# A change to a kernel

A Trainium2 kernel in raw Bass. Each change is traced through the code before it is run; then its result is given, and at the end why.

## The inputs

The reference program's inputs, by name, type and shape:

~~~text
L0_attn_a_hidden_states: float32 [2, 512, 256]
L0_attn_a_x_proj_w: float32 [48, 256]
L0_attn_a_dt_proj_w: float32 [256, 16]
L0_attn_a_dt_proj_b: float32 [256]
L0_attn_a_A_log: float32 [256, 16]
L0_attn_a_D: float32 [256]
L0_attn_b_gamma: float32 [256]
L0_attn_b_Wq: float32 [256, 2048]
L0_attn_b_Wkv: float32 [256, 256]
L0_attn_b_Wo: float32 [2048, 256]
L0_ffn_gate_w: float32 [16, 256]
L0_ffn_Wg: float32 [16, 256, 128]
L0_ffn_Wu: float32 [16, 256, 128]
L0_ffn_Wd: float32 [16, 128, 256]
L0_ffn_sWg: float32 [256, 256]
L0_ffn_sWu: float32 [256, 256]
L0_ffn_sWd: float32 [256, 256]
L1_attn_a_Wq: float32 [2048, 256]
L1_attn_a_Wk: float32 [512, 256]
L1_attn_a_Wv: float32 [512, 256]
L1_attn_a_Wo: float32 [256, 2048]
L1_attn_b_wq: float32 [256, 2048]
L1_attn_b_wk: float32 [256, 2048]
L1_attn_b_wv: float32 [256, 2048]
L1_attn_b_wo: float32 [2048, 256]
L1_ffn_gate_w: float32 [64, 256]
L1_ffn_w_gate: float32 [64, 256, 176]
L1_ffn_w_up: float32 [64, 256, 176]
L1_ffn_w_down: float32 [64, 176, 256]
L1_ffn_sw_gate: float32 [256, 352]
L1_ffn_sw_up: float32 [256, 352]
L1_ffn_sw_down: float32 [352, 256]
~~~

## The kernel

This version passes the check below. Parts that the changes do not touch are left out, as marked.

~~~python
from contextlib import ExitStack
import concourse.bass as bass
from concourse import mybir
F32 = mybir.dt.float32
BF16 = mybir.dt.bfloat16
F32R = mybir.dt.float32r
ALU = mybir.AluOpType
ACT = mybir.ActivationFunctionType
AX = mybir.AxisListType
P = 128
T, H = 1024, 256
SEQ = 512
NSEQ = T // SEQ
NT, NC = T // P, H // P
EPS = 1e-5
HEADS = 16
# ... lines 17 to 24 left out
GE = P // CAP
# ... lines 26 to 29 left out
    def __init__(self, nc, name, prime=0):
        self.sem = nc.alloc_semaphore(f"{name}_{nc.next_id()}")
        self.prime = prime
def sbuf(nc, name, shape, dtype):
    return nc.sbuf_tensor(f"{name}_{nc.next_id()}", shape, dtype)
def psum(nc, name, shape, dtype):
    return nc.psum_tensor(f"{name}_{nc.next_id()}", shape, dtype)
def wait(eng, count, n, i=0, per=0):
    if isinstance(i, int):
        n += i * per
        if n > 0:
            eng.wait_ge(count.sem, n + count.prime)
    else:
        assert n + count.prime > 0, (count.sem, n)
        eng.wait_ge(count.sem, i * per + (n + count.prime))
# ... lines 45 to 47 left out
def layer_norm(nc, g, gamma=None, again=False, split=False):
    rounds = 2 if again else 1
    stats, moved, rooted, normed, turned, kept_v, kept_a, high = counts = [
# ... lines 51 to 58 left out
    ):
        @block.vector
        def _(dve):
            for r in range(rounds):
# ... lines 63 to 73 left out
                for t in range(NT):
                    dve.tensor_scalar(g.xn[:, t, :], src[:, t, :], mv[:, t, 0:1], rstd[:, t:t + 1],
                                      ALU.subtract, ALU.mult).then_inc(normed.sem, 1)
            for c in range(NC):
                dve.wait_ge(turned.sem, c * NT + NT // 2)
# ... lines 79 to 84 left out
            for j in range(NC * NSEQ if split else 0):
                dve.wait_ge(high.sem, j + 1)
                c, cut = j // NSEQ, slice(j % NSEQ * SEQ, (j % NSEQ + 1) * SEQ)
                dve.tensor_tensor(g.xl[:, c, cut], g.xt[:, c, cut], g.xh[:, c, cut].bitcast(F32), ALU.subtract)
        @block.scalar
        def _(act):
# ... lines 91 to 93 left out
            for c in range(NC):
                act.wait_ge(turned.sem, (c + 1) * NT)
# ... lines 96 to 101 left out
                for s in range(NSEQ if split else 0):
                    act.wait_ge((kept_v, kept_a)[s].sem, c + 1)
                    cut = slice(s * SEQ, (s + 1) * SEQ)
                    act.activation(g.xh[:, c, cut], g.xt[:, c, cut], ACT.Copy).then_inc(high.sem, 1)
        @block.tensor
        def _(pe):
            for c in range(NC):
                for t in range(NT):
                    pe.wait_ge(normed.sem, NT * (rounds - 1) + t + 1)
                    pe.transpose(turn[:, c, t * P:(t + 1) * P], g.xn[:, t, c * P:(c + 1) * P],
                                 g.ident[:, :]).then_inc(turned.sem, 1)
    finish(nc, counts)
def selective_scan(nc, g, d):
# ... lines 115 to 140 left out
    ):
# ... lines 142 to 146 left out
        def _(sp):
            sp.dma_start(xw[:, :, :], d["xw"]).then_inc(c["loaded"].sem, 16)
            sp.dma_start(dtw[:, :], d["dtw"]).then_inc(c["loaded"].sem, 16)
            sp.dma_start(vecs[:, :], d["vecs"]).then_inc(c["loaded"].sem, 16)
            sp.dma_start(pick1[:, :], d["pick"]).then_inc(c["loaded"].sem, 16)
        @block.gpsimd
        def _(pool):
# ... lines 154 to 156 left out
            pool.sem_inc(c["read"].sem, c["read"].prime)
# ... lines 158 to 165 left out
        def _(pe):
# ... lines 167 to 181 left out
            pe.sem_inc(c["summed"].sem, c["summed"].prime)
            pe.wait_ge(c["split"].sem, 1)
# ... lines 184 to 204 left out
            for t in range(NT):
# ... lines 206 to 210 left out
                last.then_inc(c["turned"].sem, 1)
        @block.scalar
        def _(act):
            for s in range(NSEQ):
                act.wait_ge(c["projected"].sem, s + 1)
                act.activation(rows[:, s * SEQ:(s + 1) * SEQ], acc[0:XROWS, 0, s * SEQ:(s + 1) * SEQ],
                               ACT.Copy).then_inc(c["rows"].sem, 1)
# ... lines 218 to 230 left out
            act.sem_inc(c["copied"].sem, c["copied"].prime)
            with act.Fori(0, N_STATE // 2) as i:
                for k in range(2):
# ... lines 234 to 237 left out
                    for which, to in enumerate((bs, cs)):
# ... lines 239 to 243 left out
                        act.activation(to[:, k, :], wide[:, which, :], ACT.Copy).then_inc(c["copied"].sem, 1)
        @block.vector
        def _(dve):
# ... lines 247 to 259 left out
            dve.tensor_copy(stack[2 * HALF:A3, :], rest[2 * HALF:A3, :]).then_inc(c["split"].sem, 1)
# ... lines 261 to 270 left out
            dve.tensor_tensor(du[:, :, :], delta[:, :, :], g.xt[:, :, :], ALU.mult).then_inc(c["ready"].sem, 1)
            dve.wait_ge(c["ready"].sem, 1)
            dve.sem_inc(c["state"].sem, c["state"].prime)
            with dve.Fori(0, N_STATE // 2) as i:
                for k in range(2):
                    wait(dve, c["decay"], 2 * (k + 1), i, 4)
                    dve.memset(decay[:, k, :, 0:T:SEQ], 0.0).then_inc(c["zeroed"].sem, 1)
# ... lines 278 to 283 left out
                    for dc in range(NC):
                        wait(dve, c["driven"], 2 * k + dc + 1, i, 4)
                        wait(dve, c["read"], 2 * k + dc - 3, i, 4)
                        dve.tensor_tensor_scan(state[:, k, dc, :], decay[:, k, dc, :], drive[:, k, dc, :], 0.0,
                                               ALU.mult, ALU.add).then_inc(c["state"].sem, 1)
            for dc in range(NC):
                wait(dve, c["summed"], 2 * N_STATE - NC + dc + 1)
                wait(dve, c["read"], 2 * N_STATE)
                for s in range(NSEQ):
                    cut = slice(s * SEQ, (s + 1) * SEQ)
                    dve.scalar_tensor_tensor(state[:, 0, dc, cut], g.xt[:, dc, cut], dvec[:, dc:dc + 1],
                                             acc[:, dc, cut], ALU.mult, ALU.add).then_inc(c["gated"].sem, 1)
            for t in range(0, NT, 2):
                dve.wait_ge(c["turned"].sem, t + 2)
# ... lines 298 to 300 left out
def mixture(nc, g, d):
# ... lines 302 to 329 left out
    ):
        @block.sync
        def _(sp):
            sp.dma_start(router[:, :, :], d["router0"]).then_inc(c["loaded"].sem, 16)
            with sp.Fori(0, NU0 // 2) as i:
                for k in range(2):
                    src = d["w0"][bass.ds(2 * i + k, 1)].rearrange("o p n -> p (o n)")
                    wait(sp, c["gu_low"], k - 1, i, 2)
                    sp.dma_start(gu[:, k, :], src[:, 0:GU]).then_inc(gu_full[k].sem, 16)
                    wait(sp, c["d_low"], k - 1, i, 2)
                    sp.dma_start(wd[:, k, :], src[:, GU:]).then_inc(d_full[k].sem, 16)
        @block.tensor
        def _(pe):
            pe.sem_inc(c["down"].sem, c["down"].prime)
            pe.sem_inc(c["inner"].sem, c["inner"].prime)
# ... lines 345 to 350 left out
            def gate_up(i, n):
                k = n % 2
                wait(pe, c["gu_low"], n + 1, i, 2)
                for s in range(NSEQ):
                    wait(pe, c["prod"], 2 * n - 1 + s, i, 4)
                    cut = slice(s * SEQ, (s + 1) * SEQ)
# ... lines 357 to 364 left out
            def down(i, n):
                k = n % 2
                wait(pe, c["d_low"], n + 1, i, 2)
                for t in range(NT):
# ... lines 369 to 372 left out
                    cut = slice(t * P, (t + 1) * P)
# ... lines 374 to 388 left out
        def _(act):
            for n in ("silu", "high", "gu_high", "d_high"):
                act.sem_inc(c[n].sem, c[n].prime)
            def split_gu(i, n):
                wait(act, gu_full[n % 2], 16 * (n // 2) + 16, i, 16)
                wait(act, c["inner"], 2 * n - 2, i, 4)
                act.activation(gu_hi[:, n % 2, :], gu[:, n % 2, :], ACT.Copy).then_inc(c["gu_high"].sem, 1)
            def split_d(i, n):
                wait(act, d_full[n % 2], 16 * (n // 2) + 16, i, 16)
                wait(act, c["down"], 2 * n - 2, i, 4)
                act.activation(wd_hi[:, n % 2, :], wd[:, n % 2, :], ACT.Copy).then_inc(c["d_high"].sem, 1)
# ... lines 400 to 424 left out
        def _(pool):
            pool.sem_inc(c["gu_low"].sem, c["gu_low"].prime)
            pool.sem_inc(c["d_low"].sem, c["d_low"].prime)
            def split_gu(i, n):
                wait(pool, c["gu_high"], n + 1, i, 2)
                pool.tensor_tensor(gu_lo[:, n % 2, :], gu[:, n % 2, :], gu_hi[:, n % 2, :].bitcast(F32),
                                   ALU.subtract).then_inc(c["gu_low"].sem, 1)
            def split_d(i, n):
                wait(pool, c["d_high"], n + 1, i, 2)
                pool.tensor_tensor(wd_lo[:, n % 2, :], wd[:, n % 2, :], wd_hi[:, n % 2, :].bitcast(F32),
                                   ALU.subtract).then_inc(c["d_low"].sem, 1)
# ... lines 436 to 444 left out
        def _(dve):
            for n in ("prod", "low", "added"):
                dve.sem_inc(c[n].sem, c[n].prime)
# ... lines 448 to 453 left out
            def inner_low(i, n, s):
                wait(dve, c["high"], 2 * n + s + 1, i, 4)
                cut = slice(s * SEQ, (s + 1) * SEQ)
                dve.tensor_tensor(inner_lo[:, n % 2, cut], inner[:, s, :], inner_hi[:, n % 2, cut].bitcast(F32),
                                  ALU.subtract).then_inc(c["low"].sem, 1)
# ... lines 459 to 484 left out
            link(dve.scalar_tensor_tensor(left[:, :, :], left[:, :, :], 0.0, score[:, :, :], ALU.is_lt, ALU.mult))
# ... lines 486 to 488 left out
            link(dve.tensor_scalar(total[:, :], total[:, :], ROUTED_SCALE, None, ALU.mult))
            link(dve.tensor_tensor(weight[:, :, 0:NE0], left[:, :, :],
                                   total[:, :].unsqueeze(2).broadcast_to([P, NT, NE0]), ALU.mult))
# ... lines 492 to 508 left out
def attention(nc, g, d, name, kv_every, window):
    UNITS = HEADS * NSEQ
    U = 4 if kv_every == 4 else 2
    BODY = U * NSEQ
    LOOPS = HEADS // U - 1
    KVSLOTS = 2 if kv_every == 1 else 1
    NQ = SEQ // P
    groups = [[0, 1], [2, 3]] if window else [[0, 1], [2], [3]]
    NG = len(groups)
    keys = [list(range(max(0, t - 1) if window else 0, t + 1)) for t in range(NQ)]
    cols, psum_col, width = [], [], []
    for gr in groups:
        at = 0
        for t in gr:
            cols.append(sum(len(keys[s]) for s in range(t)) * P)
            psum_col.append(at)
            at += len(keys[t]) * P
        width.append(at)
    WIDTH = sum(width)
    def has_kv(m):
        return (m // NSEQ) % kv_every == 0
    def before(m, kind):
        if m < 0 and kv_every < HEADS:
            return before(m + BODY, kind) - before(BODY, kind)
        if m < 0:
            return m + NSEQ if kind == "rope" else NSEQ
        kv = sum(has_kv(j) for j in range(m))
        return kv if kind == "v" else m + kv
    per_rope = BODY if kv_every == HEADS else before(BODY, "rope")
# ... lines 538 to 569 stand in the diff
        o_bank = banks[:, 7, :]
        v_bank = banks[:, 2, :] if VBANK else o_bank
        mover = ["v", "a"] if window else ["v", "v", "a"]
        def turned_by(n, gi):
            own = [j for j in range(NG) if mover[j] == mover[gi]]
            return c["pt_" + mover[gi]], n * len(own) + own.index(gi) + 1, BODY * len(own)
        @block.sync
        def _(sp):
            sp.dma_start(ropes[:, 0], d["rope_q"]).then_inc(c["loaded"].sem, 16)
            sp.dma_start(ropes[:, 1], d["rope_k"]).then_inc(c["loaded"].sem, 16)
# ... lines 580 to 586 stand in the diff
                    kvh = h // kv_every
                    at = bass.ds(i * (U // kv_every) + kvh, 1)
                    wait(sp, c["vproj"], NSEQ * (kvh + 1 - KVSLOTS), i, per_v)
                    sp.dma_start(wkv[:, kvh % KVSLOTS].rearrange("p a c n -> p (a c) n"),
                                 d[name + "_kv"][at].rearrange("o p a c n -> p (o a c) n")) \
                        .then_inc(kv_full[kvh % KVSLOTS].sem, 16)
            if kv_every == HEADS:
                sp.dma_start(wkv[:, 0].rearrange("p a c n -> p (a c) n"),
                             d[name + "_kv"][0:1].rearrange("o p a c n -> p (o a c) n")).then_inc(kv_full[0].sem, 16)
            with sp.Fori(0, HEADS // U) as i:
                for h in range(U):
                    load(i, h)
            sp.dma_start(wo[:, :, :], d[name + "_o"]).then_inc(c["wo"].sem, 16)
        @block.tensor
        def _(pe):
            for n in ("proj", "vproj", "scores", "turned", "values"):
                pe.sem_inc(c[n].sem, c[n].prime)
            pe.wait_ge(c["ready"].sem, 1)
            def rope_unit(i, m, which):
                s = m % NSEQ
                r = before(m, "rope") + which
# ... lines 608 to 622 stand in the diff
                kvh = m // NSEQ // kv_every
                wait(pe, kv_full[kvh % KVSLOTS], 16 * (kvh // KVSLOTS) + 16, i, 16 * (U // kv_every) // KVSLOTS)
                wait(pe, c["vkept"], before(m, "v"), i, per_v)
                if not VBANK:
                    wait(pe, c["okept"], m - 1, i, BODY)
                for t in range(NQ):
                    for kc in range(NC):
                        last = pe.matmul(v_bank[:, t * P:(t + 1) * P],
                                         g.xt[:, kc, s * SEQ + t * P:s * SEQ + (t + 1) * P],
                                         wkv[:, kvh % KVSLOTS, 1, kc, :], start=(kc == 0), stop=(kc == NC - 1))
                last.then_inc(c["vproj"].sem, 1)
            def score(i, m, gi):
                s = m % NSEQ
                if gi == 0:
                    r = before(m + 1, "rope") if m >= 0 else 0
                    wait(pe, c["rotated"], r, i, per_rope)
                wait(pe, c["expd"], NG * (m - 1) + gi + 1, i, NG * BODY)
                for t in groups[gi]:
                    out = s_bank[gi][:, psum_col[t]:psum_col[t] + len(keys[t]) * P]
                    pe.matmul(out, q[:, s, t * P:(t + 1) * P],
                              k[:, s, keys[t][0] * P:(keys[t][-1] + 1) * P], start=True, stop=False)
                    lo = 0 if window and len(keys[t]) == 2 else 1
                    last = pe.matmul(out[:, (len(keys[t]) - 2 + lo) * P:], g.identb[:, :],
                                     mask[:, lo:, :].rearrange("p a n -> p (a n)"), start=False, stop=True)
                last.then_inc(c["scores"].sem, 1)
            def turn(i, n, gi):
                s = n % NSEQ
                wait(pe, c["normed"], NG * n + gi + 1, i, NG * BODY)
                j = NG * n + gi - 2
                cnt, at, per = turned_by(j // NG, j % NG)
                wait(pe, cnt, at, i, per)
                at = 0
                for t in groups[gi]:
                    for x in range(len(keys[t])):
                        last = pe.transpose(t_bank[(NG * n + gi) % 2][:, at:at + P],
                                            prob[:, s, cols[t] + x * P:cols[t] + (x + 1) * P], g.ident[:, :])
                        at += P
                last.then_inc(c["turned"].sem, 1)
            def sum_values(i, n):
                s = n % NSEQ
                for e in ("v", "a"):
                    own = [j for j in range(NG) if mover[j] == e]
                    wait(pe, c["pt_" + e], (n + 1) * len(own), i, BODY * len(own))
                wait(pe, c["okept"], n, i, BODY)
                wait(pe, c["vkept"], before(n + 1, "v"), i, per_v)
                if not VBANK:
                    m = min(n + 2, UNITS - i * BODY) if isinstance(i, int) else n + 2
                    wait(pe, c["vkept"], before(m, "v"), i, per_v)
                order = [0, 2, 1, 3] if window else list(range(NQ))
                for j, x in enumerate(order):
                    to = min(x + 2, NQ) * P if window else SEQ
                    last = pe.matmul(o_bank[:, x * P:to], v[:, s, x, :], pt[:, s, x, x * P:to],
                                     start=(j == 0), stop=(j == NQ - 1))
                last.then_inc(c["values"].sem, 1)
            def slot(i, n):
                static = isinstance(i, int)
                live = lambda m: not static or 0 <= i * BODY + m < UNITS
                kv = lambda m: has_kv(m) and (kv_every < HEADS or static and i * BODY + m < NSEQ)
                for gi in range(NG):
                    if live(n + 1):
                        score(i, n + 1, gi)
                    if live(n):
                        turn(i, n, gi)
                if live(n + 3):
# ... lines 687 to 689 left out
                if live(n):
                    sum_values(i, n)
                if live(n + 2) and kv(n + 2):
# ... lines 693 to 700 left out
            pe.wait_ge(c["wo"].sem, 16)
            wait(pe, c["okept"], UNITS)
            for t in range(NT):
                for h in range(HEADS):
                    last = pe.matmul(banks[:, t // 2, (t % 2) * H:(t % 2 + 1) * H], o[:, h, t * P:(t + 1) * P],
                                     wo[:, h, :], start=(h == 0), stop=(h == HEADS - 1))
                last.then_inc(c["out"].sem, 1)
        def move_turned(eng, i, n, gi):
            s = n % NSEQ
            wait(eng, c["turned"], NG * n + gi + 1, i, NG * BODY)
            wait(eng, c["values"], n - 1, i, BODY)
            at = 0
            for t in groups[gi]:
                m = len(keys[t])
                src = t_bank[(NG * n + gi) % 2][:, at:at + m * P].rearrange("p (k q) -> p k q", q=P)
                dst = pt[:, s, keys[t][0]:keys[t][-1] + 1, t * P:(t + 1) * P]
                if mover[gi] == "v":
                    last = eng.tensor_copy(dst, src)
                else:
                    last = eng.activation(dst, src, ACT.Copy)
                at += m * P
# ... lines 722 to 729 stand in the diff
                wait(act, c["rotated"], r - 1, i, per_rope)
                act.activation(swap[0:P // 2, r % 2, :], p_bank[r % 2][P // 2:P, :], ACT.Copy)
                act.activation(swap[P // 2:P, r % 2, :], p_bank[r % 2][0:P // 2, :], ACT.Copy) \
                    .then_inc(c["swapped"].sem, 1)
            def exps(i, m, gi):
                s = m % NSEQ
                wait(act, c["peak"], NG * m + gi + 1, i, NG * BODY)
                wait(act, c["turned"], NG * (m - 2) + gi + 1, i, NG * BODY)
                for t in groups[gi]:
                    n = len(keys[t]) * P
                    last = act.activation(prob[:, s, cols[t]:cols[t] + n], s_bank[gi][:, psum_col[t]:psum_col[t] + n],
                                          ACT.Exp, bias=peak[:, s, t:t + 1], accum_out=sums[:, s, t:t + 1])
                last.then_inc(c["expd"].sem, 1)
            def slot(i, n):
# ... lines 744 to 749 stand in the diff
                    if live(n + 1):
                        exps(i, n + 1, gi)
                if live(n + 3):
                    swap_halves(i, n + 3, 0)
                    if kv(n + 3):
                        swap_halves(i, n + 3, 1)
                if live(n):
                    wait(act, c["values"], n + 1, i, BODY)
                    h = n // NSEQ
                    s = n % NSEQ
                    at = bass.ds(i * U + h, 1) if not static else slice(i * U + h, i * U + h + 1)
                    act.activation(o[:, at, s * SEQ:(s + 1) * SEQ].rearrange("p a n -> p (a n)"), o_bank,
                                   ACT.Copy).then_inc(c["okept"].sem, 1)
                if live(n + 2) and kv(n + 2):
                    m = n + 2
                    wait(act, c["vproj"], before(m, "v") + 1, i, per_v)
# ... lines 766 to 771 stand in the diff
                for n in range(BODY):
                    slot(i, n)
            for n in range(BODY):
                slot(LOOPS, n)
        @block.vector
        def _(dve):
            dve.wait_ge(c["loaded"].sem, 48)
            dve.tensor_scalar(mask[:, :, :], mask1[:, :, :], NEG, None, ALU.mult) \
                .then_inc(c["ready"].sem, 1)
            for n in ("cosed", "sined", "pt_v"):
                dve.sem_inc(c[n].sem, c[n].prime)
            def peaks(i, m, gi):
                s = m % NSEQ
                wait(dve, c["scores"], NG * m + gi + 1, i, NG * BODY)
                wait(dve, c["expd"], NG * (m - 2) + gi + 1, i, NG * BODY)
                for t in groups[gi]:
                    last = dve.reduce_max(peak[:, s, t:t + 1],
                                          s_bank[gi][:, psum_col[t]:psum_col[t] + len(keys[t]) * P],
                                          axis=AX.X, negate=True)
                last.then_inc(c["peak"].sem, 1)
            def recips(i, m, gi):
                s = m % NSEQ
                wait(dve, c["expd"], NG * m + gi + 1, i, NG * BODY)
                cut = slice(groups[gi][0], groups[gi][-1] + 1)
                dve.reciprocal(recip[:, s, cut], sums[:, s, cut]).then_inc(c["recip"].sem, 1)
            def rotate(i, m, which):
                r = before(m, "rope") + which
                wait(dve, c["swapped"], r + 1, i, per_rope)
                wait(dve, c["rotated"], r - 1, i, per_rope)
                dve.tensor_tensor(cosed[:, r % 2, :], p_bank[r % 2], ropes[:, which, 0, :], ALU.mult) \
                    .then_inc(c["cosed"].sem, 1)
                dve.tensor_tensor(swap[:, r % 2, :], swap[:, r % 2, :], ropes[:, which, 1, :], ALU.mult) \
                    .then_inc(c["sined"].sem, 1)
            def slot(i, n):
                static = isinstance(i, int)
                live = lambda m: not static or 0 <= i * BODY + m < UNITS
                kv = lambda m: has_kv(m) and (kv_every < HEADS or static and i * BODY + m < NSEQ)
                for gi in range(NG):
                    if live(n + 1):
# ... lines 811 to 813 left out
                    if live(n) and mover[gi] == "v":
                        move_turned(dve, i, n, gi)
                if live(n + 1):
                    recips(i, n + 1, NG - 1)
                if live(n + 3):
                    rotate(i, n + 3, 0)
                    if kv(n + 3):
                        rotate(i, n + 3, 1)
            for n in range(-3, 0):
                slot(0, n)
            with dve.Fori(0, LOOPS) as i:
                for n in range(BODY):
                    slot(i, n)
            for n in range(BODY):
                slot(LOOPS, n)
            for t in range(0, NT, 2):
                dve.wait_ge(c["out"].sem, t + 2)
                x2 = g.x[:, t:t + 2, :].rearrange("p a h -> p (a h)")
# ... lines 832 to 838 stand in the diff
                pool.sem_inc(c["turns"].sem, 1)
                for t in groups[gi]:
                    part = prob[:, s, cols[t]:cols[t] + len(keys[t]) * P]
                    last = pool.tensor_scalar(part, part, recip[:, s, t:t + 1], None, ALU.mult)
                last.then_inc(c["normed"].sem, 1)
            def rotated(i, m, which):
                s = m % NSEQ
                r = before(m, "rope") + which
                wait(pool, c["sined"], r + 1, i, per_rope)
                wait(pool, c["cosed"], r + 1, i, per_rope)
                wait(pool, c["scores"], NG * (m - 1), i, NG * BODY)
                pool.tensor_tensor((k if which else q)[:, s, :], cosed[:, r % 2, :], swap[:, r % 2, :], ALU.add) \
                    .then_inc(c["rotated"].sem, 1)
            def slot(i, n):
# ... lines 853 to 858 stand in the diff
                if live(n + 3):
# ... lines 860 to 865 stand in the diff
                for n in range(BODY):
                    slot(i, n)
            for n in range(BODY):
                slot(LOOPS, n)
    finish(nc, c.values())
def capacity_mixture(nc, g, d):
    c = {n: Count(nc, n, p) for n, p in (
        ("loaded", 0), ("own_v", 0), ("logits", 0), ("shared_w", 0), ("peak", 0), ("expd", 0), ("masked", 0),
        ("places", 0), ("sparts", 0), ("routed", 0), ("sinner", 0), ("ssilu", 0), ("sprod", 0), ("based", 0),
        ("gu_even", 0), ("gu_odd", 0), ("d_even", 0), ("d_odd", 0),
        ("picked", 4), ("gathered", 4), ("buffered", 4), ("sloted", 4), ("spread0", 4), ("spread1", 4),
        ("kept0", 4), ("kept1", 4), ("inner", 4), ("silu", 4), ("acted", 4), ("turned", 4), ("moved", 4),
        ("down", 4), ("split", 4), ("summed", 4), ("chain", 0), ("parted", 0))}
    gu_full, d_full = (c["gu_even"], c["gu_odd"]), (c["d_even"], c["d_odd"])
    SENTINEL = 2.0
    BODY = 2
    LOOPS = NG1 // BODY - 1
    with ExitStack() as ctx:
        def sb(name, shape, dtype):
            return ctx.enter_context(sbuf(nc, name, shape, dtype))
        router = sb("router", [P, NC, NE1], F32)
        ranks1 = sb("ranks", [P, 2 * P], F32)
        ranks = sb("ranks_b", [P, 2 * P], BF16)
        slot1 = sb("slot1", [P, CAP], F32)
        own = sb("own", [P, GE * 3], F32)
        peak = sb("peak", [P, NT], F32)
        sums = sb("sums", [P, NT], F32)
        score = sb("score", [P, NT, NE1 + 2], F32)
        left = sb("left", [P, NT, NE1 + 2], F32)
        top = sb("top", [P, NT, 8], F32)
        maskb = sb("maskb", [P, NT, NE1], BF16)
        prior = sb("prior", [P, NT, NE1], BF16)
        place = sb("place", [P, NT, NE1], F32)
        wrest = sb("wrest", [P, NT, NE1], F32)
        wpart = sb("wpart", [P, NT, NE1], BF16)
        wparts = sb("wparts", [P, NT, NE1, 3], BF16)
        xrest = sb("xrest", [P, NT, H], F32)
        xparts = sb("xparts", [P, 3, NT, H], BF16)
        shgu = sb("shgu", [P, 2, NC, 2 * FF1], F32)
        shd = sb("shd", [HF1, NSH, H], F32)
        shsilu = sb("shsilu", [HF1, 2, SEQ], F32)
        shinner = sb("shinner", [HF1, NSH, T], F32)
        wgu = sb("wgu", [P, 2, GE, NC, 2 * FF1], F32)
        wd = sb("wd", [HF1, 2, GE, 2, H], F32)
        pick = sb("pick", [P, 2, NT, P], BF16)
        pickt = sb("pickt", [P, 2, T], BF16)
        buf = sb("buf", [P, 2, NC, P], F32)
        wtmp = sb("wtmp", [P, 2, GE * 3], F32)
        wslot = sb("wslot", [P, 2], F32)
        silu = sb("silu", [P, FF1], F32)
        acted = sb("acted", [P, FF1], F32)
        actt = sb("actt", [HF1, 2, P], F32)
        y = sb("y", [P, H], F32)
        yrest = sb("yrest", [P, H], F32)
        yparts = sb("yparts", [P, 2, 3, H], BF16)
        acc = ctx.enter_context(psum(nc, "acc", [P, NT, H], F32))
        banks = ctx.enter_context(psum(nc, "banks", [P, 4, SEQ], F32))
        block = ctx.enter_context(nc.Block())
        b_gather, b_weight = banks[:, 0, 0:NC * P], banks[:, 0, NC * P:NC * P + GE * 3]
        b_spread, b_inner = banks[:, 1, :], banks[:, 2, 0:2 * FF1]
# ... lines 926 to 929 left out
        def _(sp):
            for to, name in ((router[:, :, :], "router1"), (ranks1[:, :], "before"), (slot1[:, :], "slot1"),
                             (own[:, :], "own")):
                sp.dma_start(to, d[name]).then_inc(c["loaded"].sem, 16)
            sp.dma_start(shgu[:, :, :, :], d["shared1_gu"].rearrange("p a c n -> p a c n")).then_inc(c["shared_w"].sem, 16)
            sp.dma_start(shd[:, :, :], d["shared1_d"]).then_inc(c["shared_w"].sem, 16)
            with sp.Fori(0, NG1 // BODY) as i:
                for k in range(BODY):
                    at = bass.ds(BODY * i + k, 1)
                    wait(sp, c["inner"], k - 1, i, BODY)
                    sp.dma_start(wgu[:, k], d["w1_gu"][at].rearrange("o p e c n -> p (o e) c n")) \
                        .then_inc(gu_full[k].sem, 16)
                    wait(sp, c["down"], k - 1, i, BODY)
                    sp.dma_start(wd[:, k], d["w1_d"][at].rearrange("o p e c n -> p (o e) c n")) \
                        .then_inc(d_full[k].sem, 16)
        def live(i, m):
            return not isinstance(i, int) or 0 <= i * BODY + m < NG1
        @block.tensor
        def _(pe):
            for n in ("inner", "down", "gathered", "spread0", "spread1", "turned", "summed"):
                pe.sem_inc(c[n].sem, c[n].prime)
# ... lines 951 to 982 left out
            def gather(i, m):
# ... lines 984 to 993 left out
                at = bass.ds(BODY * i + m, 1) if not isinstance(i, int) else slice(BODY * i + m, BODY * i + m + 1)
# ... lines 995 to 1017 left out
            def turn(i, n):
                wait(pe, c["acted"], n + 1, i, BODY)
                wait(pe, c["split"], n, i, BODY)
                for j in range(2):
                    last = pe.transpose(b_turn[:, j * P:(j + 1) * P], acted[:, j * HF1:(j + 1) * HF1], g.ident[:, :])
                last.then_inc(c["turned"].sem, 1)
# ... lines 1024 to 1033 left out
            def sum_up(i, n):
                k = n % 2
                wait(pe, c["split"], n + 1, i, BODY)
# ... lines 1037 to 1067 left out
        def _(act):
            for n in ("buffered", "silu", "moved", "kept1"):
                act.sem_inc(c[n].sem, c[n].prime)
            act.wait_ge(c["peak"].sem, 1)
# ... lines 1072 to 1074 left out
            last.then_inc(c["expd"].sem, 1)
# ... lines 1076 to 1079 left out
            def slot(i, n):
# ... lines 1081 to 1086 left out
                if live(i, n):
# ... lines 1088 to 1090 left out
                    wait(act, c["turned"], n + 1, i, BODY)
# ... lines 1092 to 1094 left out
                if live(i, n + 1):
# ... lines 1096 to 1098 left out
                    act.activation(pickt[:, m % 2, SEQ:T], b_spread, ACT.Copy).then_inc(c["kept1"].sem, 1)
# ... lines 1100 to 1108 left out
        def _(dve):
            for n in ("picked", "sloted", "kept0", "acted", "split"):
                dve.sem_inc(c[n].sem, c[n].prime)
# ... lines 1112 to 1121 left out
            dve.reduce_max(peak[:, :], banks[:, 0, :].rearrange("p (t e) -> p t e", t=NT), axis=AX.X, negate=True) \
                .then_inc(c["peak"].sem, 1)
            dve.wait_ge(c["expd"].sem, 1)
# ... lines 1125 to 1142 left out
            def shared_product(n):
                j, s = n // NSEQ, n % NSEQ
                dve.wait_ge(c["ssilu"].sem, n + 1)
                dve.tensor_tensor(shinner[:, j, s * SEQ:(s + 1) * SEQ], shsilu[:, n % 2, :],
                                  b_sh[0:HF1, (n % 2) * 2 + 1, :], ALU.mult).then_inc(c["sprod"].sem, 1)
# ... lines 1148 to 1170 left out
            dve.sem_inc(c["parted"].sem, 1)
            def picks(i, m):
                wait(dve, c["spread1"], m - 1, i, BODY)
                at = bass.ds((BODY * i + m) * GE, GE) if not isinstance(i, int) \
# ... lines 1175 to 1180 left out
            def slot(i, n):
                if live(i, n + 1):
# ... lines 1183 to 1185 left out
                    wait(dve, c["split"], m - 1, i, BODY)
# ... lines 1187 to 1189 left out
                if live(i, n):
                    wait(dve, c["silu"], n + 1, i, BODY)
                    wait(dve, c["turned"], n, i, BODY)
# ... lines 1193 to 1201 left out
                if live(i, n):
# ... lines 1203 to 1206 left out
                    at = 4 * n if isinstance(i, int) else 4 * n
                    dve.tensor_scalar(y[:, :], b_out, wslot[:, k:k + 1], None, ALU.mult).then_inc(c["chain"].sem, 1)
                    wait(dve, c["chain"], at + 1, i, 4 * BODY)
                    dve.tensor_copy(yparts[:, k, 0, :], y[:, :]).then_inc(c["chain"].sem, 1)
                    wait(dve, c["chain"], at + 2, i, 4 * BODY)
                    dve.tensor_tensor(y[:, :], y[:, :], yparts[:, k, 0, :], ALU.subtract).then_inc(c["chain"].sem, 1)
                    wait(dve, c["chain"], at + 3, i, 4 * BODY)
                    dve.tensor_copy(yparts[:, k, 1, :], y[:, :]).then_inc(c["chain"].sem, 1)
                    wait(dve, c["chain"], at + 4, i, 4 * BODY)
                    dve.tensor_tensor(yparts[:, k, 2, :], y[:, :], yparts[:, k, 1, :], ALU.subtract) \
                        .then_inc(c["split"].sem, 1)
# ... lines 1218 to 1233 left out
def hybrid_layers_kernel(nc, ins, out):
    g = Shared()
    with (
        nc.sbuf_tensor("x", [P, NT, H], F32) as g.x,
        nc.sbuf_tensor("xn", [P, NT, H], F32) as g.xn,
        nc.sbuf_tensor("xt", [P, NC, T], F32) as g.xt,
        nc.sbuf_tensor("xh", [P, NC, T], F32R) as g.xh,
        nc.sbuf_tensor("xl", [P, NC, T], F32R) as g.xl,
        nc.sbuf_tensor("ident", [P, P], F32) as g.ident,
# ... lines 1243 to 1246 left out
        nc.sbuf_tensor("gamma", [P, NC], F32) as g.gamma,
    ):
        loaded, = counts = [Count(nc, "loaded")]
        with nc.Block() as block:
            @block.sync
            def _(sp):
                sp.dma_start(g.x[:, :, :], ins["x"]).then_inc(loaded.sem, 16)
                sp.dma_start(g.ident[:, :], ins["ident"]).then_inc(loaded.sem, 16)
                sp.dma_start(g.gamma[:, :], ins["gamma"]).then_inc(loaded.sem, 16)
                sp.wait_ge(loaded.sem, 48)
            @block.vector
            def _(dve):
                dve.memset(g.zeros[:, :], 0.0)
                dve.memset(g.eps[:, :], EPS)
                dve.memset(g.one[:, :], 1.0)
                dve.wait_ge(loaded.sem, 48)
                dve.tensor_copy(g.identb[:, :], g.ident[:, :])
        finish(nc, counts)
        stages(nc, g, ins)
        stored, = counts = [Count(nc, "stored")]
        with nc.Block() as block:
            @block.sync
            def _(sp):
                sp.dma_start(out, g.x[:, :, :]).then_inc(stored.sem, 16)
                sp.wait_ge(stored.sem, 16)
def stages(nc, g, ins):
    layer_norm(nc, g)
# ... lines 1274 to 1288 stand in the diff
def kernel(**inputs):
    import numpy as np
    import concourse.bacc as bacc
    from concourse.bass_utils import run_bass_kernel_spmd
    a = {k: np.asarray(v) for k, v in inputs.items()}
    def chunks(w):
        w = w.reshape(*w.shape[:-2], -1, P, w.shape[-1])
        return np.moveaxis(w, -3, -2)
    def heads(w):
        return np.moveaxis(chunks(w).reshape(P, NC, -1, P), 2, 0)
    def tokens(x):
        return x.reshape(NT, P, H).transpose(1, 0, 2)
    arrays = {}
    arrays["x"] = tokens(a["L0_attn_a_hidden_states"].reshape(T, H))
    arrays["ident"] = np.eye(P, dtype=np.float32)
    arrays["gamma"] = a["L0_attn_b_gamma"].reshape(NC, P).T
    w = a["L0_attn_a_x_proj_w"].T
    bc, dt = w[:, DT_RANK:], w[:, :DT_RANK]
    arrays["xw"] = chunks(np.concatenate([bc, bc, bc, dt], 1))
    dtw = np.zeros((XROWS, H), np.float32)
    dtw[XROWS - DT_RANK:] = a["L0_attn_a_dt_proj_w"].T
    arrays["dtw"] = dtw
    arrays["vecs"] = np.concatenate([
        a["L0_attn_a_dt_proj_b"].reshape(NC, P).T, a["L0_attn_a_D"].reshape(NC, P).T,
        a["L0_attn_a_A_log"].reshape(NC, P, N_STATE).transpose(1, 0, 2).reshape(P, -1)], 1)
    arrays["pick"] = np.tile(np.eye(2 * N_STATE, dtype=np.float32), (3, 1))
    gate, up, down = (a["L0_ffn_" + n] for n in ("Wg", "Wu", "Wd"))
    sgate, sup, sdown = (a["L0_ffn_s" + n] for n in ("Wg", "Wu", "Wd"))
    gate = np.concatenate([gate, sgate.reshape(H, 2, FF0).transpose(1, 0, 2)])
    up = np.concatenate([up, sup.reshape(H, 2, FF0).transpose(1, 0, 2)])
    down = np.concatenate([down, sdown.reshape(2, FF0, H)])
    arrays["w0"] = np.concatenate([chunks(gate).reshape(NU0, P, -1), chunks(up).reshape(NU0, P, -1), down], 2)
    arrays["router0"] = chunks(a["L0_ffn_gate_w"].T)
    inv = 1.0 / np.float32(10000.0) ** (np.arange(0, P, 2, dtype=np.float32) / np.float32(P))
    angle = np.arange(SEQ, dtype=np.float32)[None, :] * inv.astype(np.float32)[:, None]
    cos, sin = np.cos(angle), np.sin(angle)
    rope = np.stack([np.concatenate([cos, cos]), np.concatenate([-sin, sin])], 1)
    arrays["rope_k"] = rope
    arrays["rope_q"] = rope * np.float32(P ** -0.5)
    q, k = np.arange(P)[:, None], np.arange(P)[None, :]
    arrays["mask"] = np.concatenate([np.where(k > q, 0, 1), np.where(k > q, 1, 0)], 1).astype(np.float32)
    pairs = np.concatenate([np.arange(0, P, 2), np.arange(1, P, 2)])
    def unpaired(w):
        return w.T.reshape(H, -1, P)[:, :, pairs].reshape(H, -1)
    kv = a["L0_attn_b_Wkv"]
    weights = {
        "mqa": (a["L0_attn_b_Wq"], kv[:, :P], kv[:, P:], a["L0_attn_b_Wo"]),
        "gqa": (unpaired(a["L1_attn_a_Wq"]), unpaired(a["L1_attn_a_Wk"]), a["L1_attn_a_Wv"].T, a["L1_attn_a_Wo"].T),
        "mha": tuple(a["L1_attn_b_" + n] for n in ("wq", "wk", "wv", "wo")),
    }
    for n, (wq, wk, wv, wo) in weights.items():
        arrays[n + "_q"] = heads(wq)
        arrays[n + "_kv"] = np.stack([heads(wk), heads(wv)], 2)
        arrays[n + "_o"] = wo.reshape(HEADS, P, H).transpose(1, 0, 2)
    gu = chunks(np.concatenate([a["L1_ffn_w_gate"], a["L1_ffn_w_up"]], 2))
    arrays["w1_gu"] = gu.reshape(NG1, GE, P, NC, 2 * FF1).transpose(0, 2, 1, 3, 4)
    arrays["w1_d"] = a["L1_ffn_w_down"].reshape(NG1, GE, 2, HF1, H).transpose(0, 3, 1, 2, 4)
    arrays["shared1_gu"] = np.stack([chunks(a["L1_ffn_sw_gate"]), chunks(a["L1_ffn_sw_up"])], 1)
    arrays["shared1_d"] = a["L1_ffn_sw_down"].reshape(NSH, HF1, H).transpose(1, 0, 2)
# ... lines 1348 to 1364 left out
~~~

## The check

Each version is built for the chip and then run in the instruction-level simulator with its race detector on. The run must end, and the outputs must be finite and agree with the reference within bounds. A version can fail by a data race, a semaphore race, a deadlock, NaN or inf, wrong values, a read of memory that it has not written, or a refusal by the build. The simulator fills memory that was never written with NaN and refuses most reads of bytes that still belong to an earlier tile. The race detector takes semaphore waits and drains, with what follows from them, as order. Queue order serves between TensorE's matmuls and transposes, except in the row-tile case below; on another engine it does not order a compute instruction's write after an earlier compute instruction's read, whatever the distance. It also counts as data races, when nothing orders them, two engines on one PSUM bank and 32-partition quadrant, reads included; two matmuls from different row tiles of one tiling mode into one bank and quadrant; and two Pool instructions in which different Q7 cores both read or both write the same 16 partitions, the cores being counted from each operand's start partition. A wait on an engine's compute instruction covers its earlier compute instructions. Most reads of SBUF or PSUM bytes last written under another tensor's name are refused, padding included.

## Change 1, to the kernel above

~~~diff
--- before.py
+++ after.py
@@ -538,32 +538,38 @@
     per_v = 0 if kv_every == HEADS else before(BODY, "v")
     c = {n: Count(nc, n, p) for n, p in (
         ("loaded", 0), ("wo", 0), ("wq_even", 0), ("wq_odd", 0), ("kv_even", 0), ("kv_odd", 0), ("ready", 0), ("turns", 0),
+        ("wq_high", 2), ("wq_low", 2), ("wk_high", 2), ("wk_low", 2),
         ("proj", 8), ("swapped", 4), ("cosed", 6), ("sined", 4), ("rotated", 6),
         ("vproj", 4), ("vkept", 4), ("scores", 8), ("peak", 0), ("expd", 8), ("recip", 0), ("normed", 0),
         ("turned", 8), ("pt_v", 8), ("pt_a", 8), ("values", 6), ("okept", 4), ("out", 0))}
     wq_full, kv_full = (c["wq_even"], c["wq_odd"]), (c["kv_even"], c["kv_odd"])
     VBANK = window
-    with (
-        sbuf(nc, "wo", [P, HEADS, H], F32) as wo,
-        sbuf(nc, "wq", [P, 2, NC, P], F32) as wq,
-        sbuf(nc, "wkv", [P, KVSLOTS, 2, NC, P], F32) as wkv,
-        sbuf(nc, "ropes", [P, 2, 2, SEQ], F32) as ropes,
-        sbuf(nc, "mask1", [P, 2, P], F32) as mask1,
-        sbuf(nc, "mask", [P, 2, P], BF16) as mask,
-        sbuf(nc, "q", [P, NSEQ, SEQ], F32) as q,
-        sbuf(nc, "k", [P, NSEQ, SEQ], F32) as k,
-        sbuf(nc, "v", [P, NSEQ, NQ, P], F32) as v,
-        sbuf(nc, "swap", [P, 2, SEQ], F32) as swap,
-        sbuf(nc, "cosed", [P, 2, SEQ], F32) as cosed,
-        sbuf(nc, "prob", [P, NSEQ, WIDTH], F32) as prob,
-        sbuf(nc, "pt", [P, NSEQ, NQ, SEQ], F32) as pt,
-        sbuf(nc, "peak", [P, NSEQ, NQ], F32) as peak,
-        sbuf(nc, "sums", [P, NSEQ, NQ], F32) as sums,
-        sbuf(nc, "recip", [P, NSEQ, NQ], F32) as recip,
-        sbuf(nc, "o", [P, HEADS, T], F32) as o,
-        psum(nc, "banks", [P, 8, SEQ], F32) as banks,
-        nc.Block() as block,
-    ):
+    with ExitStack() as ctx:
+        def sb(name, shape, dtype):
+            return ctx.enter_context(sbuf(nc, name, shape, dtype))
+        wo = sb("wo", [P, HEADS, H], F32)
+        wq = sb("wq", [P, 2, NC, P], F32)
+        wkv = sb("wkv", [P, KVSLOTS, 2, NC, P], F32)
+        wq_hi = sb("wq_hi", [P, 2, NC, P], F32R)
+        wq_lo = sb("wq_lo", [P, 2, NC, P], F32R)
+        wk_hi = sb("wk_hi", [P, KVSLOTS, NC, P], F32R)
+        wk_lo = sb("wk_lo", [P, KVSLOTS, NC, P], F32R)
+        ropes = sb("ropes", [P, 2, 2, SEQ], F32)
+        mask1 = sb("mask1", [P, 2, P], F32)
+        mask = sb("mask", [P, 2, P], BF16)
+        q = sb("q", [P, NSEQ, SEQ], F32)
+        k = sb("k", [P, NSEQ, SEQ], F32)
+        v = sb("v", [P, NSEQ, NQ, P], F32)
+        swap = sb("swap", [P, 2, SEQ], F32)
+        cosed = sb("cosed", [P, 2, SEQ], F32)
+        prob = sb("prob", [P, NSEQ, WIDTH], F32)
+        pt = sb("pt", [P, NSEQ, NQ, SEQ], F32)
+        peak = sb("peak", [P, NSEQ, NQ], F32)
+        sums = sb("sums", [P, NSEQ, NQ], F32)
+        recip = sb("recip", [P, NSEQ, NQ], F32)
+        o = sb("o", [P, HEADS, T], F32)
+        banks = ctx.enter_context(psum(nc, "banks", [P, 8, SEQ], F32))
+        block = ctx.enter_context(nc.Block())
         s_bank = [banks[:, j, :] for j in range(NG)]
         t_bank = [banks[:, 3 + j, :] for j in range(2)]
         p_bank = [banks[:, 5 + j, :] for j in range(2)]
@@ -580,7 +586,7 @@
             sp.dma_start(mask1[:, :, :], d["mask"].rearrange("p (a n) -> p a n", a=2)).then_inc(c["loaded"].sem, 16)
             def load(i, h):
                 at = bass.ds(i * U + h, 1) if not isinstance(i, int) else slice(i * U + h, i * U + h + 1)
-                wait(sp, c["proj"], before(NSEQ * h - 3, "rope") + 1, i, per_rope)
+                wait(sp, c["wq_low"], h - 1, i, U)
                 sp.dma_start(wq[:, h % 2], d[name + "_q"][at].rearrange("o p c n -> p (o c) n")) \
                     .then_inc(wq_full[h % 2].sem, 16)
                 if has_kv(NSEQ * h) and kv_every < HEADS:
@@ -608,15 +614,17 @@
                 wait(pe, c["cosed"], r - 1, i, per_rope)
                 if which == 0:
                     h = m // NSEQ
-                    wait(pe, wq_full[h % 2], 16 * (h // 2) + 16, i, 16 * U // 2)
-                    w = wq[:, h % 2]
+                    wait(pe, c["wq_low"], h + 1, i, U)
+                    hi, lo = wq_hi[:, h % 2], wq_lo[:, h % 2]
                 else:
                     kvh = m // NSEQ // kv_every
-                    wait(pe, kv_full[kvh % KVSLOTS], 16 * (kvh // KVSLOTS) + 16, i, 16 * (U // kv_every) // KVSLOTS)
-                    w = wkv[:, kvh % KVSLOTS, 0]
+                    wait(pe, c["wk_low"], kvh + 1, i, U // kv_every)
+                    hi, lo = wk_hi[:, kvh % KVSLOTS], wk_lo[:, kvh % KVSLOTS]
+                cut = slice(s * SEQ, (s + 1) * SEQ)
                 for kc in range(NC):
-                    last = pe.matmul(p_bank[r % 2], w[:, kc, :], g.xt[:, kc, s * SEQ:(s + 1) * SEQ],
-                                     start=(kc == 0), stop=(kc == NC - 1))
+                    pe.matmul(p_bank[r % 2], hi[:, kc, :], g.xh[:, kc, cut], start=(kc == 0), stop=False)
+                    pe.matmul(p_bank[r % 2], hi[:, kc, :], g.xl[:, kc, cut], start=False, stop=False)
+                    last = pe.matmul(p_bank[r % 2], lo[:, kc, :], g.xh[:, kc, cut], start=False, stop=(kc == NC - 1))
                 last.then_inc(c["proj"].sem, 1)
             def value_unit(i, m):
                 s = m % NSEQ
@@ -722,8 +730,19 @@
             last.then_inc(c["pt_" + mover[gi]].sem, 1)
         @block.scalar
         def _(act):
-            for n in ("swapped", "expd", "pt_a", "okept", "vkept"):
+            for n in ("swapped", "expd", "pt_a", "okept", "vkept", "wq_high", "wk_high"):
                 act.sem_inc(c[n].sem, c[n].prime)
+            def weights_high(i, m):
+                h = m // NSEQ
+                wait(act, wq_full[h % 2], 16 * (h // 2) + 16, i, 16 * U // 2)
+                wait(act, c["proj"], before(m - 3, "rope") + 1, i, per_rope)
+                act.activation(wq_hi[:, h % 2], wq[:, h % 2], ACT.Copy).then_inc(c["wq_high"].sem, 1)
+                if has_kv(m) and (kv_every < HEADS or m == 0):
+                    kvh = h // kv_every
+                    wait(act, kv_full[kvh % KVSLOTS], 16 * (kvh // KVSLOTS) + 16, i, 16 * (U // kv_every) // KVSLOTS)
+                    wait(act, c["proj"], before((kvh - KVSLOTS) * kv_every * NSEQ + 1, "rope") + 2, i, per_rope)
+                    act.activation(wk_hi[:, kvh % KVSLOTS], wkv[:, kvh % KVSLOTS, 0], ACT.Copy) \
+                        .then_inc(c["wk_high"].sem, 1)
             def swap_halves(i, m, which):
                 r = before(m, "rope") + which
                 wait(act, c["proj"], r + 1, i, per_rope)
@@ -744,6 +763,8 @@
                 static = isinstance(i, int)
                 live = lambda m: not static or 0 <= i * BODY + m < UNITS
                 kv = lambda m: has_kv(m) and (kv_every < HEADS or static and i * BODY + m < NSEQ)
+                if n % NSEQ == 0 and live(n + 4):
+                    weights_high(i, n + 4)
                 for gi in range(NG):
                     if gi == NG - 1 and live(n):
                         move_turned(act, i, n, NG - 1)
@@ -766,6 +787,7 @@
                     wait(act, c["values"], m - 1, i, BODY)
                     act.activation(v[:, m % NSEQ].rearrange("p t n -> p (t n)"), v_bank, ACT.Copy) \
                         .then_inc(c["vkept"].sem, 1)
+            weights_high(0, 0)
             for n in range(-3, 0):
                 slot(0, n)
             with act.Fori(0, LOOPS) as i:
@@ -832,7 +854,19 @@
                 dve.tensor_tensor(x2, x2, banks[:, t // 2, :], ALU.add)
         @block.gpsimd
         def _(pool):
-            pool.sem_inc(c["rotated"].sem, c["rotated"].prime)
+            for n in ("rotated", "wq_low", "wk_low"):
+                pool.sem_inc(c[n].sem, c[n].prime)
+            def weights_low(i, m):
+                h = m // NSEQ
+                wait(pool, c["wq_high"], h + 1, i, U)
+                pool.tensor_tensor(wq_lo[:, h % 2], wq[:, h % 2], wq_hi[:, h % 2].bitcast(F32), ALU.subtract) \
+                    .then_inc(c["wq_low"].sem, 1)
+                if has_kv(m) and (kv_every < HEADS or m == 0):
+                    kvh = h // kv_every
+                    k = kvh % KVSLOTS
+                    wait(pool, c["wk_high"], kvh + 1, i, U // kv_every)
+                    pool.tensor_tensor(wk_lo[:, k], wkv[:, k, 0], wk_hi[:, k].bitcast(F32), ALU.subtract) \
+                        .then_inc(c["wk_low"].sem, 1)
             def norms(i, m, gi):
                 s = m % NSEQ
                 wait(pool, c["recip"], NG * m + gi + 1, i, NG * BODY)
@@ -853,6 +887,8 @@
                 static = isinstance(i, int)
                 live = lambda m: not static or 0 <= i * BODY + m < UNITS
                 kv = lambda m: has_kv(m) and (kv_every < HEADS or static and i * BODY + m < NSEQ)
+                if n % NSEQ == 0 and live(n + 4):
+                    weights_low(i, n + 4)
                 if live(n + 1):
                     for gi in range(NG):
                         norms(i, n + 1, gi)
@@ -860,6 +896,7 @@
                     rotated(i, n + 3, 0)
                     if kv(n + 3):
                         rotated(i, n + 3, 1)
+            weights_low(0, 0)
             for n in range(-3, 0):
                 slot(0, n)
             with pool.Fori(0, LOOPS) as i:
@@ -1274,15 +1311,15 @@
     selective_scan(nc, g, ins)
     layer_norm(nc, g, split=True)
     mixture(nc, g, ins)
-    layer_norm(nc, g, gamma=g.gamma, again=True)
+    layer_norm(nc, g, gamma=g.gamma, again=True, split=True)
     attention(nc, g, ins, "mqa", kv_every=HEADS, window=False)
     layer_norm(nc, g, split=True)
     mixture(nc, g, ins)
-    layer_norm(nc, g)
+    layer_norm(nc, g, split=True)
     attention(nc, g, ins, "gqa", kv_every=4, window=False)
     layer_norm(nc, g)
     capacity_mixture(nc, g, ins)
-    layer_norm(nc, g)
+    layer_norm(nc, g, split=True)
     attention(nc, g, ins, "mha", kv_every=1, window=True)
     layer_norm(nc, g)
     capacity_mixture(nc, g, ins)
~~~

### Trace

1. The diff in order.
 - Counts: `wq_high`, `wq_low`, `wk_high`, `wk_low` are added, prime 2.
 - Allocation: moved to an `ExitStack`. New F32R buffers are `wq_hi`/`wq_lo` (2 slots) and `wk_hi`/`wk_lo` (`KVSLOTS` slots).
 - `load`: the wait before the `wq` DMA moves from `proj` to `wq_low`, `h - 1`.
 - `rope_unit`: waits on `wq_low`/`wk_low`; three F32R matmuls per `kc` into `p_bank`, reading `g.xh` and `g.xl`.
 - ScalarE: two primes, `weights_high`, called at (0,0) and in even slots for `n + 4`.
 - Pool: two primes, `weights_low`, called in the same places.
 - `stages`: `split=True` before all three attentions.

2. Which heads get split? The prelude gives m=0 from the explicit call and m=2 from n=-2 (n=-3 and n=-1 are odd).
 - mqa/mha: U=2, BODY=4, LOOPS=7. Loop trips give m=4,6, heads 2,3 at i=0 and 14,15 at i=6. In the static tail 28+4=32 is not live. Total 16.
 - gqa: U=4, BODY=8, LOOPS=3. m=4,6,8,10 give heads 2..5, 6..9, 10..13; the tail gives m=4,6, heads 14,15. Total 16.
 - K weights: mqa only at m=0. gqa at m=0 and at m=8 in each of three trips: four. mha at every head.
 Every PE wait therefore has its increment.

3. Are the PE thresholds right? `wait(pe, c["wq_low"], h + 1, i, U)`: gqa i=1, m=8 gives h=4, so 5+4=9 beyond the prime, absolute head 8, the ninth split. K: `kvh + 1` with per `U // kv_every` is 1 for gqa; m=8, i=1 gives 3, the third K. mha per is 2; m=4, i=1 gives 3+2=5, head 4. mqa per is 0 and K units exist only for m=0,1, threshold 1. All match.

4. Can ScalarE overwrite `wq_hi` under a PE read? The wait is `before(m - 3, "rope") + 1`.
 - gqa m=4: before(1)=2, threshold 3. Head 0's last q projection is unit 1, r=2, third increment. Exact.
 - mha m=6: before(3)=6, threshold 7; unit 3 q has r=6. Exact.
 - mqa m=4, i=1 (absolute unit 8): before(1)=2, threshold 3+4=7. The last reader is absolute unit 5, r=7, needing 8. The threshold is one short.

5. Does that short wait leave a race? It sits at the start of absolute slot 4. ScalarE's preceding slot 3 ran `swap_halves(i, n + 3, 0)` for unit 6, whose wait is `proj` r+1 = 8+1 = 9. Count 9 is past 8 and on the same engine before the copy, so the read is ordered. For every later trip the previous slot always waited on unit m-2. In the static prelude m=2 asks for before(-1)+1=2, which `swap_halves` of unit 0 already required for both q and k. No race and no stall.

6. `wk_hi` reuse: gqa m=8, kvh=1: before(1)+2=4; unit 1's k is r=3, fourth increment. mha m=4: kvh=2, before(1)+2=4; m=6: before(3)+2=8, unit 3 k is r=7. First-use values are zero or negative and static, so skipped. In Fori calls m≥4, so the assertion on positive thresholds holds.

7. Pool's low buffers: `weights_low` waits on `wq_high`, `h + 1`, incremented by the ScalarE copy that came after the `proj` waits. PE reads of the old low part are thus finished. ScalarE overwriting `wq_hi` after Pool's earlier read: Pool's `wq_low` gates PE, whose `proj` gates ScalarE. Closed both ways.

8. DMA refill of `wq`: `h - 1` means head h-2's low part is finished; Pool read `wq` there and had waited for ScalarE's read of it. At i=0: h=0 waits for 1, h=1 for 2, both met by Pool's prime. At i=1, h=0, mha: -1+2+2=3, head 0's low. Correct.

9. DMA refill of `wkv` keeps its `vproj` wait. Do ScalarE and Pool finish reading half 0 before it? The k projection waits on `wk_low`, and PE executes that wait before the value unit of the same m (rope in slot m-3, value in slot m-2). So `vproj` follows from `wk_low`, which follows from `wk_high`. The full-count semaphore per slot is incremented again only after these waits have passed, so the Trainium skill's DMA caution about two transfers in flight sharing one semaphore does not apply.

10. Deadlock? ScalarE slot 0 waits for head 2 in `wq_full[0]`; SP issues it after `wq_low` 1. In mha SP earlier passed head 1's `wkv` on the primed `vproj`. Head 2's `wkv` needs `vproj` 2, units 0 and 1, PE slots -2 and -1. Those need head 0's weights and earlier slots of the movers. PE needs head 2 in slot 1. gqa m=8 is split in slot 4 and its `wkv` needs units 0,1 only. Tail: no unissued load is waited for. No cycle.

11. Operands: PE receives F32R on both sides; `start` only at kc=0 of the first, `stop` on the last `lo`. One bank, 512 fp32 columns, and nothing else opens a group in it. The Trainium skill's PSUM page has the first matmul clear the bits and the rest add. Pool touches only SBUF. `k` inside `weights_low` is local; `rotated` still sees the tile. Bitcast back to F32 keeps four-byte elements.

12. Who writes `g.xh` and `g.xl`? `layer_norm` with `split=True`, whole 2x1024, before each attention. For `gamma` the increments of `kept_v`/`kept_a` are in left-out lines; the printed copy waits `c + 1` once per chunk regardless of `rounds`, and `turned` also runs once. Nothing printed contradicts it.

13. Space, mha: attention buffers about 150,100 bytes per partition, new ones 8,192 of that; the shared ones about 42,000. Near 192,000 against about 212,900, a wide margin.

14. Weighing: the riskiest access is mqa's `wq_hi` rewrite behind a threshold one short; `swap_halves`' `wait(act, c["proj"], r + 1, i, per_rope)` closes it. The remaining doubt is the unseen gamma branch of the normalization. The forecast is a pass.

Verdict before the run: it passes the check (chance of passing: 86 in 100).

### Result

The version passed the check.

## Why change 1 passed

A near version deadlocked:

~~~text
DeadlockException: Deadlock detected!
simulate(): machine quiescent with 7 timeline(s) still parked — deadlock:
  The program has branches, so an instruction said to be still to come may never run.
  Core 0: ACT is stuck at I-2693 (EventSemaphore, just before kernel.py:741): wq_even_1756 (Sem102) is 128 and must be >= 144. Everything found on this core that adds to it has run; SP I-1827 (DMACopy, kernel.py:591) is the last in program order.
[cut]
~~~

From that version to this one (the hunks that bear on the fault; 3 others are left out):

~~~diff
--- before.py
+++ after.py
@@ -766,4 +764,6 @@
                 live = lambda m: not static or 0 <= i * BODY + m < UNITS
                 kv = lambda m: has_kv(m) and (kv_every < HEADS or static and i * BODY + m < NSEQ)
+                if n % NSEQ == 0 and live(n + 4):
+                    weights_high(i, n + 4)
                 for gi in range(NG):
                     if gi == NG - 1 and live(n):
@@ -788,6 +788,4 @@
                     act.activation(v[:, m % NSEQ].rearrange("p t n -> p (t n)"), v_bank, ACT.Copy) \
                         .then_inc(c["vkept"].sem, 1)
-                if n % NSEQ == 1 and live(n + 5):
-                    weights_high(i, n + 5)
             weights_high(0, 0)
             for n in range(-3, 0):
@@ -890,4 +888,6 @@
                 live = lambda m: not static or 0 <= i * BODY + m < UNITS
                 kv = lambda m: has_kv(m) and (kv_every < HEADS or static and i * BODY + m < NSEQ)
+                if n % NSEQ == 0 and live(n + 4):
+                    weights_low(i, n + 4)
                 if live(n + 1):
                     for gi in range(NG):
@@ -897,6 +897,4 @@
                     if kv(n + 3):
                         rotated(i, n + 3, 1)
-                if n % NSEQ == 1 and live(n + 5):
-                    weights_low(i, n + 5)
             weights_low(0, 0)
             for n in range(-3, 0):
~~~

The easiest place to break is the edge of the hardware loop. `live` tests the unit bound only for a static `i`; inside `Fori` it is always true, so a lookahead call must itself stay below `UNITS = 32`. Here `weights_high(i, n + 4)` runs at even `n`. With `BODY` 4 and `LOOPS` 7, the last dynamic call is i=6, n=2: unit 24+6=30, head 15. The static tail starts at unit 28, where `live(n + 4)` tests 32 and skips.

The near version used `if n % NSEQ == 1 and live(n + 5)`. At i=6, n=3 it split m=8, absolute unit 32, head 16, which does not exist. Its wait is 16*(4//2)+16 = 48, plus 6*16, so 144. Even heads 0 to 14 are eight loads, 128. The message prints exactly that: `wq_even_1756` "is 128 and must be >= 144", with the DMAs that add to it all run. The `BODY` 4 calls are mqa and mha; mqa, first in `stages`, is likely the one. In gqa the same expression reaches only unit 16+12=28 inside the loop.

The rule comes from the code and the message.

The trace in hindsight. The forecast was right. Step 2 decided it: it enumerated the split heads and found `m=4,6` at i=6 ending at heads 14 and 15, with 28+4=32 not live; step 10 adds that no unissued load is waited for. The trace did not single out the unchecked `live` inside `Fori` as the danger, and named the mqa `wq_hi` rewrite as riskiest instead. That is also a real risk, and step 5 closes it: threshold 7 against a needed 8, covered by the earlier wait for 9. Step 12 rested on left-out lines of `layer_norm`; the pass settles in the simulator that `g.xh` and `g.xl` are good with `gamma`.

To carry over. When a software-pipelined loop gains a lookahead call whose liveness guard is true for every dynamic index, compute the absolute unit of the last dynamic trip's furthest call and compare it, and its semaphore threshold, with the loads actually issued.
